# A change to a kernel

A Trainium2 kernel in raw Bass. Each change is traced through the code before it is run; then its result is given, and at the end why.

## The inputs

From the reference program:

~~~python
kernel_name = 'mk_flamingo_gated_d2_seqx_r4_d2bd43'
~~~

The reference program's inputs, by name, type and shape:

~~~text
x: float32 [128, 128, 256]
ctx_1024: float32 [128, 128, 256]
mask_BxSxS2_ik1: int32 [128, 128, 128]
g_xattn: float32 [2]
g_ffn: float32 [2]
L0_ffn_kernel: bfloat16 [256, 256]
L0_ffn_input_scale: float32 [1]
L0_ffn_kernel_scale: float32 [1]
L0_ffn_bias: bfloat16 [256]
L1_xattn_Wq: float32 [256, 256]
L1_xattn_bq: float32 [256]
L1_xattn_Wk: float32 [256, 256]
L1_xattn_bk: float32 [256]
L1_xattn_Wv: float32 [256, 256]
L1_xattn_bv: float32 [256]
L1_xattn_Wo: float32 [256, 256]
L1_xattn_bo: float32 [256]
L1_ffn_weight: float32 [256, 256]
L1_ffn_gamma: float32 [256]
L1_ffn_beta: float32 [256]
~~~

## The kernel

This version passes the check below. Parts that the changes do not touch are left out, as marked.

~~~python
from contextlib import ExitStack
import concourse.bass as bass
from concourse import mybir
FP32 = mybir.dt.float32
BF16 = mybir.dt.bfloat16
I32 = mybir.dt.int32
U32 = mybir.dt.uint32
ALU = mybir.AluOpType
ACT = mybir.ActivationFunctionType
AX = mybir.AxisListType
P = 128
D = 256
H = 16
DH = D // H
G = 4
HG = H // G
DC = D // P
VW = DH + 1
RING = 4
UNROLL = 2 * RING
EPS = 1e-5
SCALE = float(DH) ** -0.5
MASKED = -float(2 ** 100)
ROUND = 1.5 * 2.0 ** 23
F8_ROUND = 1.5 * 2.0 ** 20
F8_LEAST = 2.0 ** -6
F8_MOST = 448.0
F8_UP = 9.0 / 8.0 * 2.0 ** 119
# ... lines 29 to 32 left out
def build(nc, x, ctx, mask, g_xattn, g_ffn, f8_kernel, in_scale, kernel_scale, f8_bias,
          wq, bq, wk, bk, wv, bv, wo, bo, w_tern, gamma, beta, out):
    NB = x.shape[0]
# ... lines 36 to 42 left out
    with stack:
        def sb(name, shape, dt):
            return stack.enter_context(nc.sbuf_tensor(name, shape, dt))
# ... lines 46 to 49 left out
        X = sb("X", [P, NB * D], FP32)
        identf = sb("identf", [P, P], FP32)
        ident = sb("ident", [P, P], BF16)
        gate = sb("gate", [P, 4], FP32)
        scales = sb("scales", [P, 4], FP32)
        inv_sk = sb("inv_sk", [P, 1], FP32)
        f8_bias_bc = sb("f8_bias_bc", [P, D], BF16)
# ... lines 57 to 67 left out
        shift4 = sb("shift4", [P, NB], FP32)
        rstd4 = sb("rstd4", [P, NB], FP32)
        absmax = sb("absmax", [P, NB], FP32)
        U = [sb(f"U{n}", [P, 4, P], FP32)[:, :, :] for n in range(RING)]
        UM = [sb(f"UM{n}", [P, 4, 2, P], FP32)[:, :, :, :] for n in range(RING)]
        a_probs = [sb(f"probs{n}", [P, H // 2, P], FP32)[:, :, :] for n in range(2)]
        spare = sb("spare", [P, 4 * D], FP32)
        a_e = spare[:, 2 * D:4 * D]
        xn_T = sb("xn_T", [P, DC, 2, P], FP32)[:, :, :, :]
        xn_flat = xn_T.rearrange("p c b t -> p (c b t)")
        A_T_LAST = (NB - 14) // 2
# ... lines 79 to 84 left out
        V = [sb(f"V{n}", [P, H, VW], FP32) for n in range(RING)]
# ... lines 86 to 90 left out
        attn_T = sb("attn_T", [P, G, P], FP32)
# ... lines 92 to 94 left out
        nmax = sb("nmax", [P, H], FP32)
        rden = sb("rden", [P, H], FP32)
        attn = sb("attn", [P, D], FP32)
        ff_xy = sb("ff_xy", [P, 2, D], BF16)
        a_y = [sb(f"ff_y{n}", [P, 2, D], BF16)[:, :, :] for n in range(2)]
# ... lines 100 to 105 stand in the diff
        mask_b = [sb(f"mask_b{n}", [P, P], BF16)[:, :] for n in range(RING)]
        heads_eo = sb("heads_eo", [P, 2], FP32)
        a_stat = sb("a_stat", [P, 2, 4, 2], FP32)
        a_rstd = sb("a_rstd", [P, 2, 4], FP32)
        a_shift = sb("a_shift", [P, 2, 4], FP32)
        a_var = sb("a_var", [P, 4], FP32)
        zero_col = sb("zero_col", [P, 1], FP32)
        a_nmax = sb("a_nmax", [P, 2, H], FP32)
# ... lines 114 to 119 left out
        c_x = [a_probs[n // 2][:, n % 2 * HG:(n % 2 + 1) * HG, :].rearrange("p h t -> p (h t)") for n in range(RING)]
# ... lines 121 to 124 left out
        max_pair = ps("bank_max", [P, 2, HG, P], FP32)
        exp_pair = ps("bank_exp", [P, 2, HG, P], FP32)
        bank_max = [max_pair[:, n, :, :] for n in range(2)]
        bank_exp = [exp_pair[:, n, :, :] for n in range(2)]
        bank_t = [ps(f"bank_t{n}", [P, 512], FP32) for n in range(2)]
        bank_o = ps("bank_o", [P, 512], FP32)
        bank_m = ps("bank_m", [P, 512], FP32)
        bank_tb = [b[:, :].bitcast(BF16) for b in bank_t]
        bank_y = [b.rearrange("p h t -> p (h t)") for b in bank_max + bank_exp]
        bank_x = [b[:, :] for b in (*bank_t, bank_o, bank_m)]
# ... lines 135 to 137 left out
        bv_cols = attn_T[:, 0:DC, :]
# ... lines 139 to 169 left out
        a_v_made = sem("a_v_made")
# ... lines 171 to 173 left out
        a_scores = sem("a_scores")
        a_probs_made = sem("a_probs_made")
        a_attn_made = sem("a_attn_made")
        a_attn_out = sem("a_attn_out")
        a_attn_back = sem("a_attn_back")
        a_attn_normed = sem("a_attn_normed")
# ... lines 180 to 182 left out
        a_grid_made = sem("a_grid_made")
        a_grid_added = sem("a_grid_added")
        a_fq_made = sem("a_fq_made")
        a_fq_Td = sem("a_fq_Td")
        a_fq_out = sem("a_fq_out")
        a_fy_made = sem("a_fy_made")
        a_y_out = sem("a_y_out")
        a_y_used = sem("a_y_used")
# ... lines 191 to 225 left out
        c_normed_v = sem("c_normed_v")
        c_normed_p = sem("c_normed_p")
        c_Td = sem("c_Td")
        c_out = sem("c_out")
        c_q_made = sem("c_q_made")
# ... lines 231 to 237 stand in the diff
        B_LO, B_HI = -7, NB + 8
        def step_of(run, i):
            run(i, i % UNROLL, lambda off: 0 <= i + off < NB)
        def both_passes(run_a, run_b, settle=lambda: None):
            for i in range(A_LO, A_ALONE):
                step_of(run_a, i)
                if i < 13:
                    settle()
            for i in range(A_ALONE, A_HI):
                step_of(run_a, i)
                settle()
                step_of(run_b, i - AB)
                settle()
            for i in range(B_ALONE, B_HI):
                step_of(run_b, i)
                if i < 9 or i >= NB - 8:
                    settle()
        def steps_c(run, lo, hi):
            for i in range(lo, hi):
                run(i, i % RING, lambda off: 0 <= i + off < NB // 2)
        def xs(b):
            return X[:, b * D:(b + 1) * D]
        def xs2(b):
            return X[:, b * D:(b + 2) * D]
# ... lines 262 to 266 left out
        def ctx_landed(b, again):
            return ctx_in[b % RING], 16 * (again * NB // RING + b // RING + 1)
        def sh_T_landed(b, again):
            return sh_T_in[b % 2], 16 * (again * NB // 2 + b // 2 + 1)
# ... lines 271 to 274 left out
        def upto(n):
            return min(max(n, 0), NB)
# ... lines 277 to 283 left out
        def _(sp):
            for tile, src in ((gate[:, 0:2], rows(g_xattn)), (gate[:, 2:4], rows(g_ffn)),
                              (scales[:, 0:1], rows(in_scale)), (scales[:, 1:2], rows(kernel_scale)),
                              (f8_bias_bc[:, :], rows(f8_bias)),
# ... lines 288 to 295 left out
                sp.dma_start(tile, src).then_inc(consts_in, 16)
            for n, w in enumerate((wq, wk, wv, wo, w_tern)):
                sp.dma_start(X[:, (NB - 10 + 2 * n) * D:(NB - 8 + 2 * n) * D].rearrange("p (c n) -> p c n", c=DC),
                             w.rearrange("(c p) n -> p c n", p=P)).then_inc(weights_in, 16)
            def step_a(i, k, live):
                if i == 13:
                    sp.wait_ge(tern_made, 1)
                if live(3):
                    if live(-1):
                        sp.wait_ge(a_v_made, i)
                    sp.dma_start(a_ctx[(k + 3) % RING], ctx_d[:, i + 3, :]).then_inc(ctx_in[(k + 3) % RING], 16)
                if live(7):
                    sp.dma_start(xs(i + 7), x_d[:, i + 7, :]).then_inc(x_in[(k + 7) % UNROLL], 16)
                if live(0):
# ... lines 310 to 315 stand in the diff
            def step_b(i, k, live):
                if live(4):
                    if i < 0:
                        sp.wait_ge(a_v_made, NB + i + 1)
                        sp.wait_ge(*ctx_T_landed(NB + i))
                    else:
                        sp.wait_ge(b_v_proj, i + 1)
                    sp.dma_start(a_ctx[k % RING], out_d[:, i + 4, :]).then_inc(ctx_in[k % RING], 16)
                if live(3):
                    if live(1):
                        sp.wait_ge(b_mask_made, i + 2)
                    sp.dma_start(mask_i[(k + 1) % 2], mask_d[:, i + 3, :]).then_inc(mask_in[(k + 1) % 2], 16)
                if live(0):
                    sp.wait_ge(b_mask_made, i + 1)
                    if live(-2):
                        sp.wait_ge(b_exp_seeded, 2 * i - 2)
                    sp.dma_start(mask_T[k % 2], mask_b[k % RING], transpose=True).then_inc(mask_T_in[k % 2], 16)
                    sp.wait_ge(b_shift_made, i + 1)
                    if live(-2):
                        sp.wait_ge(b_scores, 2 * i - 2)
                    sp.dma_start(sh_T[k % 2].rearrange("p (b t) -> p b t", b=4), sh, transpose=True)\
                      .then_inc(sh_T_in[k % 2], 16)
            for i in range(A_LO, A_HI):
                step_of(step_a, i)
            for i in range(B_LO, B_HI):
                step_of(step_b, i)
            sp.drain().then_inc(pass_end, 1)
            sp.wait_ge(pass_end, 5)
            for i in range(NB // 2):
                sp.wait_ge(c_x_done, i + 1)
                sp.dma_start(out_d[:, 2 * i:2 * i + 2, :], x_view[:, 2 * i:2 * i + 2, :]).then_inc(stored[i % RING], 16)
            for n in range(RING):
                sp.wait_ge(stored[n], 16 * (NB // 2 // RING))
        @block.gpsimd
        def _(pool):
            own = [0]
            def mine(ins):
                own[0] += 1
                ins.then_inc(pool_own, 1)
            def settle():
                pool.wait_ge(pool_own, own[0])
            mine(nc.gpsimd.memset(ident[:, :], 0.0))
            mine(nc.gpsimd.memset(identf[:, :], 0.0))
            settle()
            for m in (ident, identf):
# ... lines 361 to 376 left out
            def step_a(i, k, live):
                odd = k % 2 == 1
                if odd and (live(3) or live(-5)):
# ... lines 380 to 382 left out
                    mine(nc.gpsimd.tensor_tensor(a_var[:, lo:hi], a_stat[:, s, lo:hi, 1],
                                                 eps_col[:, 0:1].broadcast_to([P, hi - lo]), ALU.add))
                    nc.gpsimd.tensor_tensor(a_shift[:, s, lo:hi], zero_col[:, 0:1].broadcast_to([P, hi - lo]),
                                            a_stat[:, s, lo:hi, 0], ALU.subtract).then_inc(a_stats_got, 1)
                    settle()
                    mine(nc.gpsimd.tensor_tensor(a_rstd[:, s, lo:hi], a_var[:, lo:hi],
                                                 eps_col[:, 1:2].broadcast_to([P, hi - lo]), ALU.pow))
                    settle()
                    nc.gpsimd.tensor_tensor(a_shift[:, s, lo:hi], a_shift[:, s, lo:hi], a_rstd[:, s, lo:hi], ALU.mult)\
                      .then_inc(a_norm, 1)
                if live(1):
                    s = (k + 1) % RING
                    pool.wait_ge(a_in_out, i + 2)
                    mine(nc.gpsimd.tensor_scalar(UM[s][:, :, 0, :], U[s][:, :, :], heads_eo[:, 0:1], 0.0,
                                                 ALU.mult, ALU.add))
                    nc.gpsimd.tensor_scalar(UM[s][:, :, 1, :], U[s][:, :, :], heads_eo[:, 1:2], 0.0,
                                            ALU.mult, ALU.add).then_inc(a_masked, 1)
                if live(-3):
                    pool.wait_ge(a_attn_normed, i - 2)
                    nc.gpsimd.tensor_tensor(xs(i - 3), xs(i - 3), attn[:, :], ALU.add).then_inc(a_x_added, 1)
                if live(1):
                    nc.gpsimd.tensor_scalar(V[s][:, :, 0:DH], a_ctx[s].rearrange("p (h d) -> p h d", d=DH),
                                            gate[:, 0:1], 0.0, ALU.mult, ALU.add).then_inc(a_v_made, 1)
# ... lines 406 to 410 left out
                if odd and live(-7):
                    pool.wait_ge(a_grid_made, (i - 7) // 2 + 1)
                    grid_of = a_t((i - 7) // 2)
                    nc.gpsimd.tensor_tensor(grid_of, grid_of, a_e, ALU.add).then_inc(a_grid_added, 1)
            def step_b(i, k, live):
                odd = k % 2 == 1
                s = k // 2 % 2
                if odd and (live(5) or live(-7)):
# ... lines 419 to 428 left out
                    if live(-7):
                        mine(nc.gpsimd.tensor_tensor(rstd4[:, i - 7:i - 5], a_rstd[:, s, 0:2],
                                                     zero_col[:, 0:1].broadcast_to([P, 2]), ALU.add))
                        nc.gpsimd.tensor_tensor(shift4[:, i - 7:i - 5], a_shift[:, s, 0:2], a_rstd[:, s, 0:2],
                                                ALU.mult).then_inc(b_n2_ready, 1)
                    if live(5):
                        nc.gpsimd.tensor_tensor(a_shift[:, s, 2:4], a_shift[:, s, 2:4], a_rstd[:, s, 2:4], ALU.mult)\
                          .then_inc(b_n1_made, 1)
                if live(1):
                    if odd:
                        pool.wait_ge(b_qk_made, i + 3)
                    mine(nc.gpsimd.tensor_scalar(k_eo[(k + 1) % 2][:, :, 0, :], kT[(k + 1) % UNROLL], heads_eo[:, 0:1],
                                                 0.0, ALU.mult, ALU.add))
                    nc.gpsimd.tensor_scalar(k_eo[(k + 1) % 2][:, :, 1, :], kT[(k + 1) % UNROLL], heads_eo[:, 1:2], 0.0,
                                            ALU.mult, ALU.add).then_inc(b_masked, 1)
                if live(0):
                    for e in range(2):
                        mine(nc.gpsimd.tensor_scalar(q_eo[k % RING][:, :, e, :], qT[k % RING], heads_eo[:, e:e + 1], 0.0,
                                                     ALU.mult, ALU.add))
                    mine(nc.gpsimd.tensor_tensor(xs(i), xs(i), bo_bc[:, :], ALU.add))
                if live(-7):
                    pool.wait_ge(b_n2_made, i - 6)
                    mine(nc.gpsimd.tensor_tensor(n2[k % 2], n2[k % 2], gamma_bc[:, :], ALU.mult))
                    settle()
                    nc.gpsimd.tensor_tensor(n2[k % 2], n2[k % 2], beta_bc[:, :], ALU.add).then_inc(b_n2_scaled, 1)
                if live(0):
                    if live(-1):
                        pool.wait_ge(*sh_T_landed(i - 1, 1))
                    else:
                        pool.wait_ge(*sh_T_landed(NB - 1, 0))
                    pool.wait_ge(b_max_made, i + 1)
                    top_of_shift(k % 2).then_inc(b_shift_made, 1)
            both_passes(step_a, step_b, settle)
            pool.drain().then_inc(pass_end, 1)
            pool.wait_ge(pass_end, 5)
            def step_c(i, k, live):
                if live(3):
                    if live(-1):
                        pool.wait_ge(c_Td, i)
                    for n in range(2):
                        b = 2 * i + 6 + n
                        nc.gpsimd.tensor_scalar(c_x[(k + 3) % RING][:, n * D:(n + 1) * D], xs(b), col(rstd4, b),
                                                col(shift4, b), ALU.mult, ALU.add).then_inc(c_normed_p, 1)
            steps_c(step_c, 0, NB // 2)
        @block.scalar
        def _(act):
            act.wait_ge(consts_in, 16 * CONSTS)
            nc.scalar.activation(gate[:, :], gate[:, :], ACT.Tanh).then_inc(gates_made, 1)
            for n in range(4):
                act.wait_ge(set_w_T, n + 1)
                nc.scalar.activation(wT[n][:, :, :].rearrange("p c n -> p (c n)"), bank_t[n % 2][:, :], ACT.Copy)\
                  .then_inc(set_w_out, 1)
            act.wait_ge(set_w_T, 5)
            nc.scalar.activation(tern[:, :, :].rearrange("p c n -> p (c n)"), bank_t[0][:, :], ACT.Copy)\
              .then_inc(tern_made, 1)
            def attn_copy():
                return nc.scalar.activation(attn_T[:, :, :].rearrange("p g t -> p (g t)"), bank_o[:, :], ACT.Copy)
            def exp_of(n):
                return nc.scalar.activation(a_probs[n], exp_pair[:, :, :, :].rearrange("p i h t -> p (i h) t"), ACT.Exp,
                                            scale=SCALE)
            def normed(dst, b, s, n):
                return nc.scalar.activation(dst, xs(b), ACT.Identity, bias=a_shift[:, s, n:n + 1],
                                            scale=a_rstd[:, s, n:n + 1])
            def step_a(i, k, live):
                odd = k % 2 == 1
                if odd and live(2):
                    normed(a_xn[1], i + 2, (k // 2 + 1) % 2, 3).then_inc(a_xn_made, 1)
                if not odd and live(-5):
                    normed(ff_xy[:, 1, :], i - 5, (k + 7) // 2 % 2, 1).then_inc(a_fx_made, 1)
                if live(-2):
                    act.wait_ge(a_scores, 2 * (i - 2) + 1)
                    exp_of(1).then_inc(a_probs_made, 1)
                if live(1):
                    if live(-3):
                        act.wait_ge(*ctx_T_landed(i - 3))
# ... lines 504 to 515 stand in the diff
                        act.wait_ge(a_fq_made, p)
                    elif p >= 2:
                        act.wait_ge(a_fq_made, p - 1)
                    act.wait_ge(a_fx_made, p + 1)
                    nc.scalar.activation(a_t(p), ff_xy[:, :, :].rearrange("p b n -> p (b n)"), ACT.Copy,
                                         scale=scales[:, 2:3]).then_inc(a_ff_scaled, 1)
# ... lines 522 to 527 stand in the diff
                    if live(-7):
                        act.wait_ge(a_ff_scaled, (i - 7) // 2 + 1)
# ... lines 530 to 542 stand in the diff
                                            ACT.Copy)
            def step_b(i, k, live):
                odd = k % 2 == 1
                if live(5) and not live(4):
                    act.wait_ge(b_primed, 1)
# ... lines 548 to 553 left out
                if not odd and live(4):
# ... lines 555 to 557 left out
                if live(-7):
                    if odd:
# ... lines 560 to 562 left out
                    nc.scalar.activation(n2[k % 2], xs(i - 7), ACT.Identity, bias=col(shift4, i - 7),
                                         scale=col(rstd4, i - 7)).then_inc(b_n2_made, 1)
# ... lines 565 to 567 left out
                if live(-3):
                    act.wait_ge(b_cn_Td, i - 2)
                    nc.scalar.activation(cn_nT.rearrange("p c t -> p (c t)"), bank_t[1][:, D:2 * D], ACT.Copy)\
                      .then_inc(b_cn_out, 1)
                if live(1):
                    act.wait_ge(b_v_proj, i + 2)
                    nc.scalar.activation(V[(k + 1) % RING][:, :, 0:DH],
                                         bank_m[:, 0:D].rearrange("p (h d) -> p h d", d=DH), ACT.Copy)\
# ... lines 576 to 581 left out
                if live(4):
                    act.wait_ge(b_in_Td, i + 5)
                    nc.scalar.activation(xn_T[:, :, k % 2, :], bank_t[0][:, 0:D].rearrange("p (c t) -> p c t", c=DC),
                                         ACT.Copy).then_inc(b_in_out, 1)
                if live(-2):
                    act.wait_ge(b_attn_made, i - 1)
                    attn_copy().then_inc(b_attn_out, 1)
            both_passes(step_a, step_b)
            act.drain().then_inc(pass_end, 1)
            act.wait_ge(pass_end, 5)
            def step_c(i, k, live):
                if live(0):
                    act.wait_ge(c_Td, i + 1)
                    for c in range(DC):
                        last = nc.scalar.activation(c_f[k][:, c, :, :],
                                                    bank_x[k].rearrange("p (b c t) -> p c b t", b=2, c=DC)[:, c],
                                                    ACT.Identity, bias=gb_T[:, 1, c:c + 1], scale=gb_T[:, 0, c:c + 1])
                    last.then_inc(c_out, 1)
                if i < 0:
                    nc.scalar.activation(c_x[(k + 3) % RING][:, 0:D], xs(2 * i + 6), ACT.Identity,
                                         bias=col(shift4, 2 * i + 6), scale=col(rstd4, 2 * i + 6))\
                      .then_inc(c_normed, 1)
            steps_c(step_c, -3, NB // 2)
        @block.vector
        def _(vec):
            own = [0]
            def mine(ins):
                own[0] += 1
                ins.then_inc(vec_own, 1)
                return own[0]
# ... lines 612 to 618 stand in the diff
                return a_stats_done[0]
            def edge():
                settle()
                vec.wait_ge(a_stats, a_stats_done[0])
                if b_stats_done[0]:
                    vec.wait_ge(b_stats, b_stats_done[0])
            def b_stat_of(ins):
                b_stats_done[0] += 1
                ins.then_inc(b_stats, 1)
                return b_stats_done[0]
            mine(v.memset(ones, 1.0))
            mine(v.memset(a_stat[:, :, :, :], 1.0))
            mine(v.memset(bank_o[:, :], 0.0))
            vec.wait_ge(consts_in, 16 * CONSTS)
            v.tensor_copy(bv_cols, bv_T[:, :].rearrange("p (c o) -> p c o", o=1).broadcast_to([P, DC, P]))\
             .then_inc(bv_made, 1)
            mine(v.reciprocal(scales[:, 2:3], scales[:, 0:1]))
            mine(v.reciprocal(inv_sk[:, :], scales[:, 1:2]))
            mine(v.tensor_tensor(scales[:, 3:4], scales[:, 0:1], scales[:, 1:2], ALU.mult))
            settle()
            mine(v.tensor_scalar(scales[:, 3:4], scales[:, 3:4], 1.0 / (F8_UP * F8_DOWN), None, ALU.mult))
            vec.wait_ge(ident_made, 2)
            eo = identf[:, :].rearrange("p (a e d) -> p a e d", e=2, d=DH)
            for e in range(2):
                mine(v.tensor_reduce(heads_eo[:, e:e + 1], eo[:, :, e, :], axis=AX.XY, op=ALU.max))
            def round_f8(dst, t, e):
                mine(v.tensor_scalar(e.bitcast(U32), t.bitcast(U32), EXPONENT, None, ALU.bitwise_and))
                settle()
                mine(v.tensor_scalar(e, e, F8_LEAST, F8_ROUND, ALU.max, ALU.mult))
                settle()
                mine(v.tensor_tensor(t, t, e, ALU.add))
                settle()
                return v.tensor_tensor(dst, t, e, ALU.subtract)
            for c in range(DC):
                mine(v.tensor_scalar(ff_t[:, :], f8_w[:, c, :], inv_sk[:, :], None, ALU.mult))
                settle()
                mine(round_f8(attn[:, :], ff_t[:, :], ff_e[:, :]))
                settle()
                mine(v.scalar_tensor_tensor(ff_e[:, :], attn[:, :], -1.0, attn[:, :], ALU.mult, ALU.max))
# ... lines 658 to 660 left out
                mine(v.reciprocal(ff_t[:, :], ff_e[:, :]))
                mine(v.tensor_scalar(attn[:, :], attn[:, :], F8_DOWN, None, ALU.mult))
                settle()
                mine(v.scalar_tensor_tensor(f8_w[:, c, :], ff_t[:, :], 0.0, attn[:, :], ALU.mult, ALU.add))
                settle()
            vec.wait_ge(weights_in, 16 * 5)
            wt = X[:, (NB - 2) * D:NB * D]
            absw = scratch2[:, 2 * D:4 * D]
            mine(v.scalar_tensor_tensor(absw, wt, -1.0, wt, ALU.mult, ALU.max))
# ... lines 670 to 672 left out
            mine(v.tensor_scalar(nmax[:, 1:2], bank_m[:, 0:1], 1.0 / (D * D), THRESHOLD, ALU.mult, ALU.mult))
            settle()
            mine(v.tensor_scalar(nmax[:, 2:3], nmax[:, 1:2], -1.0, None, ALU.mult))
# ... lines 676 to 679 left out
            mine(v.tensor_tensor(kept, absw, kept, ALU.mult))
# ... lines 681 to 687 left out
            mine(v.tensor_scalar(nmax[:, 5:6], bank_m[:, 1:2], 1.0, None, ALU.max))
            settle()
            mine(v.reciprocal(nmax[:, 6:7], nmax[:, 5:6]))
            settle()
            mine(v.tensor_tensor(alpha[:, :], bank_m[:, 2:3], nmax[:, 6:7], ALU.mult))
            vec.wait_ge(gates_made, 1)
            vec.wait_ge(bv_out, 1)
            mine(v.tensor_tensor(bo_bc[:, :], max_pair[:, 0, 0:2, :].rearrange("p h t -> p (h t)"), bo_bc[:, :], ALU.add))
            settle()
            mine(v.tensor_scalar(bo_bc[:, :], bo_bc[:, :], gate[:, 1:2], None, ALU.mult))
# ... lines 698 to 705 stand in the diff
                return v.tensor_reduce(a_nmax[:, k2, n * H // 2:(n + 1) * H // 2],
                                       max_pair[:, :, :, :].rearrange("p i h t -> p (i h) t"), axis=AX.X,
                                       op=ALU.max, negate=True)
# ... lines 709 to 760 stand in the diff
            def max_seed(ring):
                return v.tensor_copy(max_pair[:, :, :, :].rearrange("p i h t -> p (i h) t"),
                                     mask_b[ring].rearrange("p (o t) -> p o t", o=1).broadcast_to([P, H // 2, P]))
            def step_b(i, k, live):
                odd = k % 2 == 1
# ... lines 766 to 768 left out
                if live(-4):
                    vec.wait_ge(b_y_made, i - 3)
                    v.scalar_tensor_tensor(xs(i - 4), bank_m[:, D:2 * D], gate[:, 1:2], xs(i - 4),
                                           ALU.mult, ALU.add).then_inc(b_y_added, 1)
# ... lines 773 to 782 left out
                if live(-3):
                    vec.wait_ge(b_attn_back, i - 2)
                    mine(v.reciprocal(rden[:, :], bank_oh[:, :, DH]))
                    settle()
                    attn_scaled().then_inc(b_attn_normed, 1)
                if live(1):
                    vec.wait_ge(*mask_landed(i + 1))
                    v.tensor_scalar(mask_b[(k + 1) % RING], mask_i[(k + 1) % 2], 0.0, MASKED,
                                    ALU.is_equal, ALU.mult).then_inc(b_mask_made, 1)
                def biased(pair, part):
                    return v.tensor_tensor(pair.rearrange("p c b t -> p c (b t)"),
                                           bank_t[0][:, :].rearrange("p (c n) -> p c n", c=DC),
                                           bqk_T[:, part * DC:(part + 1) * DC].rearrange("p (c o) -> p c o", o=1)
                                           .broadcast_to([P, DC, 2 * P]), ALU.add)
                if odd and live(1) or not odd and live(2):
                    vec.wait_ge(b_qk_proj, i + 3)
                    (biased(k_pair[(k + 1) // 2 % RING], 1) if odd else biased(q_pair[(k + 2) // 2 % 2], 0))\
                        .then_inc(b_qk_made, 1)
                if odd and (live(7) or live(-5)) and (live(3) or live(-9)) and not live(0):
# ... lines 802 to 820 left out
            both_passes(step_a, step_b, edge)
            vec.wait_ge(b_n2_used, NB)
            mine(v.tensor_reduce(nmax[:, 0:1], absmax[:, :], axis=AX.X, op=ALU.max))
            settle()
            v.tensor_copy(spread, nmax[:, 0:1].broadcast_to([P, P])).then_inc(scale_in, 1)
            vec.wait_ge(scale_all, 1)
            mine(v.tensor_reduce(nmax[:, 1:2], bank_t[0][:, 0:P], axis=AX.X, op=ALU.max))
            settle()
            mine(v.tensor_scalar(nmax[:, 2:3], nmax[:, 1:2], 1e-8, 1.0 / QMAX, ALU.max, ALU.mult))
            settle()
            mine(v.reciprocal(nmax[:, 3:4], nmax[:, 2:3]))
            mine(v.tensor_tensor(nmax[:, 4:5], nmax[:, 2:3], alpha[:, :], ALU.mult))
            settle()
            mine(v.tensor_scalar(rstd4[:, :], rstd4[:, :], nmax[:, 3:4], None, ALU.mult))
            mine(v.tensor_scalar(shift4[:, :], shift4[:, :], nmax[:, 3:4], None, ALU.mult))
            mine(v.tensor_scalar(gb_T[:, 1, :], gb_T[:, 1, :], nmax[:, 3:4], None, ALU.mult))
# ... lines 837 to 839 left out
            def step_c(i, k, live):
                if live(0):
                    vec.wait_ge(c_out, i + 1)
                    v.tensor_scalar(c_qT[k].rearrange("p c b t -> p (c b t)"), c_f[k].rearrange("p c b t -> p (c b t)"),
                                    ROUND, ROUND, ALU.add, ALU.subtract).then_inc(c_q_made, 1)
                if live(-1):
                    vec.wait_ge(c_y_made, i)
                    v.scalar_tensor_tensor(xs2(2 * i - 2), bank_y[(k + 3) % RING],
                                           nmax[:, 4:5], xs2(2 * i - 2), ALU.mult, ALU.add).then_inc(c_x_done, 1)
                if i < 0:
                    v.tensor_scalar(c_x[(k + 3) % RING][:, D:2 * D], xs(2 * i + 7), col(rstd4, 2 * i + 7),
                                    col(shift4, 2 * i + 7), ALU.mult, ALU.add).then_inc(c_normed_v, 1)
            steps_c(step_c, -3, NB // 2 + 1)
        @block.tensor
        def _(pe):
# ... lines 855 to 857 left out
            def weight_T(n):
                w = X[:, (NB - 10 + 2 * n) * D:(NB - 8 + 2 * n) * D]
                for ic in range(DC):
                    for oc in range(DC):
                        last = nc.tensor.transpose(
                            bank_t[n % 2][:, (ic * DC + oc) * P:(ic * DC + oc + 1) * P],
                            w[:, oc * D + ic * P:oc * D + (ic + 1) * P], identf[:, :])
# ... lines 865 to 870 left out
            mm(bank_m[:, 0:1], ones, nmax[:, 0:1], start=True, stop=True).then_inc(tern_tot, 1)
            pe.wait_ge(tern_sum, 2)
            mm(bank_m[:, 1:3], ones, nmax[:, 3:5], start=True, stop=True).then_inc(tern_tot, 1)
            pe.wait_ge(set_w_out, 4)
            weight_T(4)
            pe.wait_ge(bv_made, 1)
            for c in range(DC):
                last = mm(max_pair[:, 0, 0:2, :].rearrange("p h t -> p (h t)"), bv_cols[:, c, :], woT[:, c, :],
# ... lines 879 to 889 stand in the diff
                    if r == 3 and masked:
                        pe.wait_ge(a_masked, masked)
                    last = mm(exp_pair[:, r % 2, :, :], ones_b[32 * r:32 * r + 32, :],
                              sh_T[ring][32 * r:32 * r + 32, :], start=start, stop=False, skip_group_check=True)
                return last
# ... lines 895 to 900 left out
            def weigh(k4, n, c, j):
                r, e = 2 * n + j // 2, j % 2
                return mm(bank_o[32 * j:32 * j + VW, (2 * c + n) * P:(2 * c + n + 1) * P],
                          V[k4][:, 8 * c + 2 * r + e, :], a_probs[n][:, r % 2 * HG + 2 * c + e, :],
                          start=True, stop=True)
            def fill_a(i, n, k, live):
                now = (U[k % RING][:, 0:DC], UM[k % RING][:, DC:2 * DC])
                before = (U[(k + 2) % RING][:, DC:2 * DC], UM[(k + 2) % RING][:, 0:DC])
                lo, hi = 2 * n, 2 * (1 - n)
                if live(-2):
                    if n == 1:
# ... lines 912 to 917 stand in the diff
                for c in range(DC):
                    if live(0):
                        if c == 0 and n + 2 * i > 0:
                            pe.wait_ge(a_max_made, 2 * i + n)
                        max_mm(lo, c, now, True)
                        last = max_mm(lo + 1, c, now, True)
                        if c == DC - 1:
                            last.then_inc(a_max_scores, 1)
                    if live(-2):
                        exp_mm(hi, c, before)
                        last = exp_mm(hi + 1, c, before)
                        if c == DC - 1:
                            last.then_inc(a_scores, 1)
# ... lines 931 to 939 stand in the diff
                    for n in range(DC):
                        nc.tensor.transpose(bank_t[0][:, n * P:(n + 1) * P], a_xn[(k + 1) % 2][:, n * P:(n + 1) * P],
                                            identf[:, :])
                    pe.wait_ge(*ctx_landed(i + 1, 0))
                    for n in range(DC):
# ... lines 945 to 950 stand in the diff
                        for c in range(DC):
# ... lines 952 to 979 stand in the diff
                lo, hi = 2 * n, 2 * (1 - n)
                for c in range(DC):
                    if live(0):
                        if c == 0:
# ... lines 984 to 993 left out
                if live(-2):
                    if n == 0:
                        pe.wait_ge(*sh_T_landed(i - 2, 1))
                    add_shift(n, k % 2, False).then_inc(b_scores, 1)
            def step_b(i, k, live):
                odd = k % 2 == 1
                if live(5) and not live(4):
                    for b in bank_max + bank_exp:
                        last = mm(b, ident[:, :], ident[:, :].rearrange("p (o t) -> p o t", o=1)
                                  .broadcast_to([P, HG, P]), start=True, stop=True, skip_group_check=True)
                    last.then_inc(b_primed, 1)
                if live(0) and not live(-3):
                    pe.wait_ge(b_masked, i + 1)
                if live(-2) and not live(2):
                    pe.wait_ge(b_shift_made, i - 1)
                fill_b(i, 0, k, live)
                if live(-3):
                    pe.wait_ge(b_attn_out, i - 2)
                    attn_transposes(i + 1 if odd and live(1) else None).then_inc(b_attn_back, 1)
                elif odd and live(1):
# ... lines 1014 to 1017 left out
                def project_pair(w, src):
                    for n in range(DC):
                        for c in range(DC):
                            if n == 1 and c == 0 and live(-1):
                                pe.wait_ge(b_shift_made, i)
                            last = mm(bank_t[0][:, n * D:(n + 1) * D].rearrange("p (b t) -> p b t", b=2),
                                      w[:, c, n * P:(n + 1) * P], src(c), start=c == 0, stop=c == DC - 1)
                    last.then_inc(b_qk_proj, 1)
                if odd and live(1):
                    project_pair(wkT, lambda c: ctx_pair[(k + 1) // 2 % 2][:, :, c, :])
                elif not odd and live(2):
                    project_pair(wqT, lambda c: xn_T[:, c, :, :])
                fill_b(i, 1, k, live)
                if live(-3):
                    pe.wait_ge(b_attn_normed, i - 2)
                    for c in range(DC):
                        if c == 1 and live(4):
                            pe.wait_ge(b_xn_made, i + 5)
                        last = nc.tensor.transpose(bank_t[1][:, D + c * P:D + (c + 1) * P], attn[:, c * P:(c + 1) * P],
                                                   identf[:, :])
                    last.then_inc(b_cn_Td, 1)
                if odd and live(1) or not odd and live(2):
                    pe.wait_ge(b_qk_made, i + 3)
                if live(4):
                    if not live(-3):
                        pe.wait_ge(b_xn_made, i + 5)
                    for c in range(DC):
                        last = nc.tensor.transpose(bank_t[0][:, c * P:(c + 1) * P], a_xn[k % 2][:, c * P:(c + 1) * P],
                                                   identf[:, :])
# ... lines 1047 to 1049 left out
                if live(1) and not live(-2) and (k + AB) % 2 == 1:
                    pe.wait_ge(a_y_out, (i + AB - 9) // 2 + 1)
                if live(1):
                    for c in range(DC):
                        last = mm(bank_m[:, 0:D], ctx_T[(k + 1) % RING][:, c, :], wvT[:, c, :],
                                  start=c == 0, stop=c == DC - 1)
                    last.then_inc(b_v_proj, 1)
                if live(-2):
                    for c in range(DC):
                        for j in range(HG):
                            weigh((k + 2) % RING, 1, c, j)
                    for c in range(DC):
                        for j in range(HG):
# ... lines 1063 to 1066 left out
                            last = weigh((k + 2) % RING, 0, c, j)
                    last.then_inc(b_attn_made, 1)
                if live(-3):
# ... lines 1070 to 1072 left out
                    for c in range(DC):
                        last = mm(bank_m[:, D:2 * D], cn_nT[:, c, :], woT[:, c, :], start=c == 0, stop=c == DC - 1)
# ... lines 1075 to 1079 left out
            nc.tensor.transpose(bank_t[0][:, 0:P], spread, identf[:, :]).then_inc(scale_all, 1)
# ... lines 1081 to 1121 left out
~~~

## The check

Each version is built for the chip and then run in the instruction-level simulator with its race detector on. The run must end, and the outputs must be finite and agree with the reference within bounds. A version can fail by a data race, a semaphore race, a deadlock, NaN or inf, wrong values, a read of memory that it has not written, or a refusal by the build. The simulator fills memory that was never written with NaN and refuses most reads of bytes that still belong to an earlier tile.

## Change 1, to the kernel above

~~~diff
--- before.py
+++ after.py
@@ -100,6 +100,7 @@
         n2 = [t.rearrange("p b n -> p (b n)").bitcast(FP32) for t in a_y]
         ff_t, ff_e = n2
         ff_qq = sb("ff_qq", [P, 2, D], BF16)
+        ff_qT = sb("ff_qT", [P, 2 * DC, P], BF16)
         ff_qT2 = sb("ff_qT2", [P, 2 * DC, P], BF16)
         cn_nT = ff_xy[:, :, :].rearrange("p c n -> p (c n)").bitcast(FP32).rearrange("p (c t) -> p c t", c=DC)
         mask_i = [sb(f"mask_i{n}", [P, P], I32)[:, :] for n in range(2)]
@@ -231,7 +232,7 @@
         c_y_made = sem("c_y_made")
         c_x_done = sem("c_x_done")
         stored = [sem(f"stored{n}") for n in range(RING)]
-        A_LO, A_HI = -7, NB + 9
+        A_LO, A_HI = -7, NB + 11
         A_ALONE = NB - 1
         AB = A_ALONE + 7
         B_ALONE = A_HI - AB
@@ -310,6 +311,13 @@
                     sp.wait_ge(a_in_out, i + 1)
                     sp.dma_start(out_d[:, i, :], U[k % RING][:, DC:2 * DC, :].rearrange("p c t -> p (c t)"))\
                       .then_inc(ctx_T_out[k % RING], 16)
+                if k % 2 == 0 and live(-8):
+                    sp.wait_ge(a_fq_made, (i - 8) // 2 + 1)
+                    if live(-10):
+                        sp.wait_ge(a_fq_out, (i - 10) // 2 + 1)
+                    sp.dma_start(ff_qT[:, :, :], ff_qq[:, :, :].rearrange("p b n -> p (b n)"), transpose=True)\
+                      .then_inc(a_fq_Td, 16)
+                if live(0):
                     sp.wait_ge(a_shift_made, i + 1)
                     sp.dma_start(sh_T[k % 2].rearrange("p (b t) -> p b t", b=4), sh, transpose=True)\
                       .then_inc(sh_T_in[k % 2], 16)
@@ -504,12 +512,16 @@
                     act.wait_ge(a_in_Td, i + 2)
                     nc.scalar.activation(U[(k + 1) % RING][:, :, :].rearrange("p c t -> p (c t)"), bank_t[0][:, :],
                                          ACT.Copy).then_inc(a_in_out, 1)
+                if live(-3):
+                    act.wait_ge(a_attn_made, i - 2)
+                    attn_copy().then_inc(a_attn_out, 1)
                 if odd and live(-9):
-                    if live(-13):
-                        act.wait_ge(a_y_used, (i - 13) // 2 + 1)
-                    act.wait_ge(a_fy_made, (i - 9) // 2 + 1)
-                    nc.scalar.activation(a_y[(k + 7) // 2 % 2].rearrange("p b n -> p (b n)"), bank_m[:, :],
-                                         ACT.Copy, scale=scales[:, 3:4]).then_inc(a_y_out, 1)
+                    act.wait_ge(a_fq_Td, 16 * ((i - 9) // 2 + 1))
+                    if live(-11):
+                        act.wait_ge(a_fy_made, (i - 11) // 2 + 1)
+                    nc.scalar.activation(ff_qT2[:, :, :].rearrange("p c t -> p (c t)"),
+                                         ff_qT[:, :, :].rearrange("p c t -> p (c t)"),
+                                         ACT.Copy, scale=F8_UP).then_inc(a_fq_out, 1)
                 if not odd and live(-6):
                     p = (i - 6) // 2
                     if p > A_T_LAST:
@@ -522,6 +534,12 @@
                 if live(-2):
                     act.wait_ge(a_scores, 2 * (i - 2) + 2)
                     exp_of(0).then_inc(a_probs_made, 1)
+                if odd and live(-9):
+                    if live(-13):
+                        act.wait_ge(a_y_used, (i - 13) // 2 + 1)
+                    act.wait_ge(a_fy_made, (i - 9) // 2 + 1)
+                    nc.scalar.activation(a_y[(k + 7) // 2 % 2].rearrange("p b n -> p (b n)"), bank_m[:, :],
+                                         ACT.Copy, scale=scales[:, 3:4]).then_inc(a_y_out, 1)
                 if odd and (live(3) or live(-5)):
                     act.wait_ge(a_norm, (i + 3) // 2 + 1)
                 if odd and live(-5):
@@ -530,13 +548,6 @@
                     normed(ff_xy[:, 0, :], i - 5, k // 2 % 2, 0)
                 if not odd and live(2):
                     normed(a_xn[0], i + 2, (k // 2 + 1) % 2, 2).then_inc(a_xn_made, 1)
-                if not odd and live(-8):
-                    act.wait_ge(a_fq_Td, (i - 8) // 2 + 1)
-                    nc.scalar.activation(ff_qT2[:, :, :].rearrange("p c t -> p (c t)"), bank_tb[1][:, 4 * P:8 * P],
-                                         ACT.Copy, scale=F8_UP).then_inc(a_fq_out, 1)
-                if live(-2):
-                    act.wait_ge(a_attn_made, i - 1)
-                    attn_copy().then_inc(a_attn_out, 1)
             def exp_seed(ring):
                 return nc.scalar.activation(exp_pair[:, :, :, :].rearrange("p i h t -> p (i h) t"),
                                             mask_T[ring].rearrange("p (o t) -> p o t", o=1).broadcast_to([P, H // 2, P]),
@@ -612,7 +623,7 @@
             def settle(n=None):
                 vec.wait_ge(vec_own, own[0] if n is None else n)
             v = nc.vector
-            a_stats_done, b_stats_done = [0], [0]
+            a_stats_done, b_stats_done, n_y = [0], [0], [0]
             def a_stat_of(ins):
                 a_stats_done[0] += 1
                 ins.then_inc(a_stats, 1)
@@ -698,8 +709,9 @@
             settle()
             v.tensor_tensor(alpha[:, :], alpha[:, :], gate[:, 3:4], ALU.mult).then_inc(setup_done, 1)
             bank_oh = bank_o[:, :].rearrange("p (h c) -> p h c", h=H)
-            def attn_scaled():
-                return v.tensor_tensor(attn[:, :].rearrange("p (h d) -> p h d", d=DH), bank_oh[:, :, 0:DH],
+            bank_ah = bank_t[1][:, :].rearrange("p (h c) -> p h c", h=H)
+            def attn_scaled(bank=bank_oh):
+                return v.tensor_tensor(attn[:, :].rearrange("p (h d) -> p h d", d=DH), bank[:, :, 0:DH],
                                        rden[:, :].rearrange("p (h o) -> p h o", o=1).broadcast_to([P, H, DH]),
                                        ALU.mult)
             def max_of(n, k2):
@@ -709,52 +721,51 @@
             def step_a(i, k, live):
                 odd = k % 2 == 1
                 s, n = (k + 1) // 2 % 2, (k + 1) % 2
-                y = a_y[(k + 6) // 2 % 2]
+                y = a_y[(k + 5) // 2 % 2]
                 if live(0):
                     vec.wait_ge(a_max_scores, 2 * i + 1)
                     max_of(0, k % 2).then_inc(a_max_made, 1)
-                if live(-3):
-                    vec.wait_ge(a_attn_back, i - 2)
-                    n_rden = mine(v.reciprocal(rden[:, :], bank_oh[:, :, DH]))
                 if live(5):
                     vec.wait_ge(*x_landed(i + 5))
                     n_bn = a_stat_of(v.bn_stats(st6[:, :], xs(i + 5)))
-                if live(-3):
-                    settle(n_rden)
-                    attn_scaled().then_inc(a_attn_normed, 1)
                 if odd and (live(5) or live(-3)) and (live(1) or live(-7)) and not live(0):
                     vec.wait_ge(a_stats_got, (i + 1) // 2 + 1)
                 if live(5):
                     vec.wait_ge(a_stats, n_bn)
                     a_stat_of(v.bn_aggr(a_stat[:, s, 2 + n, :], st6[:, :]))
                 if not odd and live(-8):
-                    if live(-10) and not live(0):
-                        vec.wait_ge(a_fq_Td, (i - 10) // 2 + 1)
+                    if live(-10):
+                        vec.wait_ge(a_fq_Td, 16 * ((i - 10) // 2 + 1))
                     vec.wait_ge(a_grid_added, (i - 8) // 2 + 1)
                     v.tensor_tensor(ff_qq[:, :, :].rearrange("p b n -> p (b n)"), a_t((i - 8) // 2), a_e,
                                     ALU.subtract)\
                      .then_inc(a_fq_made, 1)
+                if odd and live(-11):
+                    vec.wait_ge(a_y_out, (i - 11) // 2 + 1)
+                    n_y[0] = mine(v.tensor_tensor(y, y, f8_bias_bc[:, :].rearrange("p (b n) -> p b n", b=1)
+                                                  .broadcast_to([P, 2, D]), ALU.add))
                 if live(0):
                     vec.wait_ge(a_max_scores, 2 * i + 2)
                     max_of(1, k % 2).then_inc(a_max_made, 1)
+                if live(-3):
+                    vec.wait_ge(a_attn_back, i - 2)
+                    n_rden = mine(v.reciprocal(rden[:, :], bank_ah[:, :, DH]))
+                    settle(n_rden)
+                    attn_scaled(bank_ah).then_inc(a_attn_normed, 1)
                 if odd and live(-7):
                     vec.wait_ge(a_ff_scaled, (i - 7) // 2 + 1)
                     n_e = mine(v.tensor_scalar(a_e.bitcast(U32), a_t((i - 7) // 2).bitcast(U32), EXPONENT, None,
                                                ALU.bitwise_and))
-                if not odd and live(-10):
-                    vec.wait_ge(a_y_out, (i - 10) // 2 + 1)
-                    n_y = mine(v.tensor_tensor(y, y, f8_bias_bc[:, :].rearrange("p (b n) -> p b n", b=1)
-                                               .broadcast_to([P, 2, D]), ALU.add))
+                if odd and live(-7):
+                    settle(n_e)
+                    v.tensor_scalar(a_e, a_e, F8_LEAST, F8_ROUND, ALU.max, ALU.mult).then_inc(a_grid_made, 1)
+                if not odd and live(-12):
+                    settle(n_y[0])
+                    v.scalar_tensor_tensor(xs2(i - 12), y.rearrange("p b n -> p (b n)"), gate[:, 2:3],
+                                           xs2(i - 12), ALU.mult, ALU.add).then_inc(a_y_used, 1)
                 if live(-3):
                     vec.wait_ge(a_x_added, i - 2)
                     n_bn = a_stat_of(v.bn_stats(st6f[:, :], xs(i - 3)))
-                if odd and live(-7):
-                    settle(n_e)
-                    v.tensor_scalar(a_e, a_e, F8_LEAST, F8_ROUND, ALU.max, ALU.mult).then_inc(a_grid_made, 1)
-                if not odd and live(-10):
-                    settle(n_y)
-                    v.scalar_tensor_tensor(xs2(i - 10), y.rearrange("p b n -> p (b n)"), gate[:, 2:3],
-                                           xs2(i - 10), ALU.mult, ALU.add).then_inc(a_y_used, 1)
                 if live(-3):
                     vec.wait_ge(a_stats, n_bn)
                     a_stat_of(v.bn_aggr(a_stat[:, s, n, :], st6f[:, :]))
@@ -879,11 +890,11 @@
                           start=c == 0, stop=c == DC - 1)
             last.then_inc(bv_out, 1)
             pe.wait_ge(setup_done, 1)
-            def attn_transposes(ctx_of=None):
+            def attn_transposes(ctx_of=None, to=bank_o):
                 for g in range(G):
                     if ctx_of is not None and g >= 2:
                         pe.wait_ge(*ctx_landed(ctx_of + g - 2, 1))
-                    last = nc.tensor.transpose(bank_o[:, g * P:(g + 1) * P], attn_T[:, g, :], identf[:, :])
+                    last = nc.tensor.transpose(to[:, g * P:(g + 1) * P], attn_T[:, g, :], identf[:, :])
                 return last
             def add_shift(n, ring, start, masked=0):
                 for r in (2 * (1 - n), 2 * (1 - n) + 1):
@@ -912,6 +923,8 @@
                         pe.wait_ge(a_probs_made, 2 * (i - 2) + 1)
                     else:
                         pe.wait_ge(*sh_T_landed(i - 2, 0))
+                    if n == 0 and live(-3):
+                        pe.wait_ge(a_probs_made, 2 * (i - 3) + 2)
                     add_shift(n, k % 2, True, i + 1 if live(0) and n == 0 else 0)
                 elif live(0):
                     pe.wait_ge(a_masked, i + 1)
@@ -931,9 +944,6 @@
             def step_a(i, k, live):
                 odd = k % 2 == 1
                 fill_a(i, 0, k, live)
-                if live(-3):
-                    pe.wait_ge(a_attn_out, i - 2)
-                    attn_transposes().then_inc(a_attn_back, 1)
                 if live(1):
                     s = (k + 1) % RING
                     pe.wait_ge(a_xn_made, i + 2)
@@ -945,6 +955,26 @@
                         last = nc.tensor.transpose(bank_t[0][:, (DC + n) * P:(DC + n + 1) * P],
                                                    a_ctx[s][:, n * P:(n + 1) * P], identf[:, :])
                     last.then_inc(a_in_Td, 1)
+                if live(-3):
+                    pe.wait_ge(a_probs_made, 2 * (i - 3) + 2)
+                    for c in range(DC):
+                        for j in range(HG):
+                            last = weigh((k + 1) % RING, 0, c, j)
+                    last.then_inc(a_attn_made, 1)
+                fill_a(i, 1, k, live)
+                if live(-3):
+                    pe.wait_ge(a_attn_out, i - 2)
+                    if live(-4):
+                        pe.wait_ge(a_attn_normed, i - 3)
+                    attn_transposes(to=bank_t[1]).then_inc(a_attn_back, 1)
+                if live(-2):
+                    for c in range(DC):
+                        for j in range(HG):
+                            if c == 0 and j == 0:
+                                pe.wait_ge(a_probs_made, 2 * (i - 2) + 1)
+                            if c == 0 and j == 1:
+                                pe.wait_ge(a_v_made, i - 1)
+                            weigh((k + 2) % RING, 1, c, j)
                 if odd and live(-9):
                     pe.wait_ge(a_fq_out, (i - 9) // 2 + 1)
                     for b in range(2):
@@ -952,28 +982,6 @@
                             last = mm(bank_m[:, b * D:(b + 1) * D], ff_qT2[:, DC * b + c, :], f8_w[:, c, :],
                                       start=c == 0, stop=c == DC - 1)
                     last.then_inc(a_fy_made, 1)
-                fill_a(i, 1, k, live)
-                if live(-2):
-                    if live(-3):
-                        pe.wait_ge(a_attn_normed, i - 2)
-                    if not live(0):
-                        pe.wait_ge(a_v_made, i - 1)
-                if live(-2):
-                    for c in range(DC):
-                        for j in range(HG):
-                            weigh((k + 2) % RING, 1, c, j)
-                if not odd and live(-8):
-                    pe.wait_ge(a_fq_made, (i - 8) // 2 + 1)
-                    for n in range(2 * DC):
-                        last = nc.tensor.transpose(bank_tb[1][:, (4 + n) * P:(5 + n) * P],
-                                                   ff_qq[:, n // DC, n % DC * P:(n % DC + 1) * P], ident[:, :])
-                    last.then_inc(a_fq_Td, 1)
-                if live(-2):
-                    pe.wait_ge(a_probs_made, 2 * (i - 2) + 2)
-                    for c in range(DC):
-                        for j in range(HG):
-                            last = weigh((k + 2) % RING, 0, c, j)
-                    last.then_inc(a_attn_made, 1)
             def fill_b(i, n, k, live):
                 now = (qT[k % RING], k_eo[k % 2])
                 before = (kT[(k + 6) % UNROLL], q_eo[(k + 2) % RING])
~~~

### Trace

1. The hunks in order.
   - `ff_qT` is added: 2·2·128 bf16, 1 KiB per partition.
   - `A_HI` goes from NB+9 to NB+11, so `B_ALONE = A_HI - AB` goes from 3 to 5; `AB` stays at NB+6.
   - SP `step_a` gains a transposing DMA from `ff_qq` to `ff_qT`, with waits on `a_fq_made` and `a_fq_out`; it increments `a_fq_Td` by 16.
   - ACT: `attn_copy` serves block i-3 before `exp_of(0)`; the `ff_qT2` copy reads `ff_qT` at odd i; the `a_y` copy moves after `exp_of(0)`.
   - DVE: normalisation reads `bank_t[1]` as `bank_ah`; the bias add moves to odd `live(-11)` and the residual to even `live(-12)`.
   - PE: `weigh(..., 0)` is delayed to block i-3, attention transposes go to `bank_t[1]`, the quantised transposes disappear, and waits move.

2. Is the new DMA's shape right? `ff_qq` flattens to [128, 512] bf16, and `ff_qT[p, c, t]` holds column 128c+p of row t. This matches `ff_qT2[:, DC * b + c, :]`, and `sh` already goes out through the same four-block form. The Trainium skill's DMA page asks for an HWDGE issuer, a 2-byte dtype and an SBUF destination, and all three hold. Every printed transpose DMA is on SP, so a second transposing stream is not seen.

3. Are the `ff_qT` handshakes sound? For pair p, the DMA goes out in SP step 2p+8 after `a_fq_made` p+1 and `a_fq_out` p. ACT reads in step 2p+9 after `a_fq_Td` 16(p+1). DVE rewrites `ff_qq` for p only after `a_fq_Td` 16p. At p=0 there is no earlier reader; at p=1 the values are 2, 1, 32 and 16. DMA p+1 waits for ACT's read, so two DMAs never mix increments on `a_fq_Td`. These lines agree.

4. Does delaying `weigh(..., 0)` let something overwrite its operands? Pool writes V of block i+1 in step i, which is the slot of block i-3. That write follows `pool.wait_ge(a_attn_normed, i - 2)`, which needs the weigh of i-3. `exp_of(0)` rewrites `a_probs[0]` after ACT's `act.wait_ge(a_attn_made, i - 2)`. `exp_pair` is reused in `fill_a(i, 0)` only after the new `pe.wait_ge(a_probs_made, 2 * (i - 3) + 2)`. Each slot has its wait.

5. `weigh` for j=0 runs before `pe.wait_ge(a_v_made, i - 1)`, which stands at j=1. Is V of block i-2 ready? In the same PE step, `fill_a(i, 0)` waits for `sh_T_landed(i - 2, 0)`. That DMA followed `a_shift_made` i-1; the increment's A-pass line is left out. `a_masked` i+1 comes from Pool step i-1, after V of i-2 from step i-3, and covers every i below NB. GpSimd cores are FIFO and completion joins all eight. For the last two trips the order as traced here rests partly on the omitted line, so no fault is claimed.

6. PSUM: `bank_o` gets part 1 of block i-2 after `pe.wait_ge(a_attn_out, i - 2)`, so the ACT read is over. `bank_t[1]` is rewritten after `a_attn_normed` i-3, so DVE's read of block i-4 is over. The removed quantised transposes were the other printed A-pass use of that bank. `bank_m` for pair p follows `a_fq_out` p+1, issued on ACT after the `a_y` copy of p-1. ACT is FIFO, so the bank is free.

7. The `a_y` parity: ACT writes index (i+7)/2 at i=2p+9, which is p mod 2. DVE uses (k+5)//2, which is also p mod 2 at i=2p+11 and at 2p+12. The last residual is at NB+10, inside the new `A_HI`. ACT's `a_y_used` p-1 comes from DVE step 2p+8. The counts match.

8. The new SP waits: can SP afford to stop in the late steps of pass A? SP does not use `both_passes`. It runs `for i in range(A_LO, A_HI): step_of(step_a, i)` to the end, and only then `for i in range(B_LO, B_HI): step_of(step_b, i)`. The printed earlier SP work in `step_a` ended with `live(0)`, so SP could move on to B after step NB-1. The new block is live for even i up to NB+6, since NB is a multiple of 8 through the `stored` ring.

9. At i=NB+6, SP executes `sp.wait_ge(a_fq_made, (i - 8) // 2 + 1)`, which asks for NB/2. That last increment comes from DVE in `step_a(NB+6)`: `if not odd and live(-8)` with pair NB/2-1.

10. What does DVE do before it? `both_passes` interleaves: `step_a(NB+5)`, then `step_b(NB+5-AB)` = `step_b(-1)`, then `step_a(NB+6)`. In `step_b(-1)`, `live(1)` holds, and `vec.wait_ge(*mask_landed(i + 1))` asks for mask block 0. The printed DMA for that block, into `mask_i[(k + 1) % 2]` with `mask_in`, is in SP `step_b(-3)`, under `if live(3)`.

11. Could block 0's mask come from elsewhere? `live(3)` in `step_b` covers blocks 0 to NB-1 in full, so it is this load's place; `mask_landed` itself is left out, but its wait must cover that load. SP cannot reach it before passing i=NB+6. The cycle is therefore: SP at NB+6 waits for DVE `step_a(NB+6)`; DVE sits in `step_b(-1)`; that waits for SP `step_b(-3)`. Earlier SP stops, at NB, NB+2 and NB+4, need DVE `step_a(NB+4)` at most, which precedes `step_b(-1)` and is reachable. No timing breaks the cycle at NB+6.

12. Weighing: the buffer and bank handshakes traced hold, apart from the V read, whose trace rests partly on an omitted line. The SP cycle is met on every schedule, near the hand-over from pass A to pass B. The forecast is a deadlock: SP waiting on `a_fq_made` and DVE waiting for the first mask.

Verdict before the run: it deadlocks (chance of passing: 4 in 100).

### Result

The version failed with a data race.

~~~text
PsumBankConflict: PSUM bank conflict (core 0): PE WRITE(bank_exp) and the earlier Activation READ(bank_exp) both use PSUM bank 2, partitions 0-31, and nothing orders them: the earlier instruction is Activation instruction #952 and engine PE is only synchronized with Activation instructions through #951.
Prior Instruction I-9402 : ACT Activation wait:S[a_scores]>=256 out=[dt.float32@probs0_set:[[1024, 128], [1, 1024]]] in=[dt.float32@bank_exp_set:[[1024, 128], [1, 1024]], 0, 0.25, 0] func=ActivationFunctionType.Exp  update:S[a_probs_made]++1
Current Instruction I-26818 :  PE Matmult out=[dt.float32@bank_exp_set:[[1024, 128], [1, 512]]] in=[dt.bfloat16@ident_set:[[128, 128], [0, 4], [1, 128]], dt.bfloat16@ident_set:[[128, 128], [1, 128]]] start_tensor_calc=True stop_tensor_calc=True tile_size=(128, 128) tile_position=(0, 0) 
~~~

## Trying a fix

The `a_scores` wait for 256 belongs to ACT's `exp_of(0)`. 2*(i-2)+2 = 256 gives i = 129, block 127, so NB is 128. The PE write is the identity `mm` of `step_b(-5)`. AB is 134, so it directly follows PE `step_a(129)`. Formerly `weigh(..., 0)` of block 127 in that step waited for `a_probs_made` 256; the change moved the wait to `step_a(130)`, behind the priming. The guard added in `fill_a` needs `live(-2)` and reaches only block 126 at i = 129. The priming must wait for 2*NB itself, which keeps the delayed weigh. Steps 8 to 11 of the trace also hold: SP `step_a(134)` waits for DVE `step_a(134)`, behind `step_b(-1)` and its mask. SP must interleave the passes as the other engines do.

~~~diff
--- before.py
+++ after.py
@@ -344,8 +344,5 @@
                     sp.dma_start(sh_T[k % 2].rearrange("p (b t) -> p b t", b=4), sh, transpose=True)\
                       .then_inc(sh_T_in[k % 2], 16)
-            for i in range(A_LO, A_HI):
-                step_of(step_a, i)
-            for i in range(B_LO, B_HI):
-                step_of(step_b, i)
+            both_passes(step_a, step_b)
             sp.drain().then_inc(pass_end, 1)
             sp.wait_ge(pass_end, 5)
@@ -1007,4 +1004,5 @@
                 odd = k % 2 == 1
                 if live(5) and not live(4):
+                    pe.wait_ge(a_probs_made, 2 * NB)
                     for b in bank_max + bank_exp:
                         last = mm(b, ident[:, :], ident[:, :].rearrange("p (o t) -> p o t", o=1)
~~~

ACT reaches its last A-pass `exp_of(0)` before waiting for `b_primed`, so the PE wait can be met and orders the bank. On SP, `step_b(-3)` now loads mask 0 after `step_a(131)`, before the stop at 134, and `step_b(-1)` needs only `b_mask_made` 1. Each DMA keeps its waits. The risk is another ordering near the hand-over that the moved weigh used to supply, perhaps on a left-out line; the printed buffers show none. Chance of passing: 80 in 100.

The patched version passed the check.

The run confirms that both hunks together pass (the patched version was not run on a chip); neither was tested alone. The patch cures the race and keeps the delayed weigh. It orders a little more than the race needs: priming `bank_max` now waits too, though a wait before the first `bank_exp` matmul would do. Corrections: "needs only `b_mask_made` 1" is false, as `sp.wait_ge(a_v_made, NB + i + 1)` and `ctx_T_landed(NB + i)` stand there too; "must interleave" is too strong, as an earlier mask load breaks that cycle. Whether that load alone would be enough rests on left-out lines, since the pass-B loads into `a_ctx` stand behind the same SP stop.

## Why change 1 failed

The rule that decides the case is on the Trainium skill's PSUM page: a TensorE write and a ScalarE read of one bank and quadrant must be ordered. Before the change, the last weigh's own wait gave that order to the priming behind it. The page measures a collision error and wrong reader data, so the same overlap on a chip can give wrong probabilities; this version was not run on one.

The trace in hindsight. Step 4 went wrong. It quoted the new `a_probs_made` wait in `fill_a(i, 0)` and closed with "Each slot has its wait", as if `fill_a` were the only next writer of `exp_pair`. The priming loop `for b in bank_max + bank_exp:` is printed and was never visited. No step followed the removed wait into the PE order `step_a(129)`, `step_b(-5)`. Step 6 skipped these banks, and step 12's "buffer and bank handshakes traced hold" inherited the gap.

The SP cycle of steps 8 to 11 survives a recount and is likely a second, later fault, hidden by the earlier report. It was not run in isolation: the patched version, with `both_passes(step_a, step_b)` on SP, removes it together with the race. The verdict erred in naming it as the failure that the run would report.

To carry over. When a change delays work by a block and its completion wait moves along, check each later writer of the buffer or bank that the wait also guarded, including one-time code at the hand-over between two interleaved passes.
